# A change to a kernel

A Trainium2 kernel in raw Bass. Each change is traced through the code before it is run; then its result is given, and at the end why.

## The inputs

From the reference program:

~~~python
kernel_name = 'mk_xattn_ffn_d4_seqx_r4_7d67ff'
~~~

The reference program's inputs, by name, type and shape:

~~~text
x: float32 [8, 256, 256]
ctx_1024: float32 [8, 256, 256]
mask_BxS2_bk0: bool [8, 256]
L0_xattn_rms_scale: float32 [256]
L0_xattn_q_w: float32 [4, 256, 64]
L0_xattn_kv_w: float32 [2, 1, 256, 64]
L0_xattn_out_w: float32 [4, 64, 256]
L0_ffn_Wg: float32 [256, 8]
L0_ffn_W1: float32 [8, 256, 512]
L0_ffn_b1: float32 [8, 512]
L0_ffn_W2: float32 [8, 512, 256]
L0_ffn_b2: float32 [8, 256]
L1_xattn_Wq: float32 [256, 256]
L1_xattn_bq: float32 [256]
L1_xattn_Wk: float32 [256, 256]
L1_xattn_bk: float32 [256]
L1_xattn_Wv: float32 [256, 256]
L1_xattn_bv: float32 [256]
L1_xattn_Wo: float32 [256, 256]
L1_xattn_bo: float32 [256]
L1_ffn_gate_W: float32 [256, 8]
L1_ffn_gate_b: float32 [8]
L1_ffn_W1: float32 [8, 256, 512]
L1_ffn_b1: float32 [8, 512]
L1_ffn_W2: float32 [8, 512, 256]
L1_ffn_b2: float32 [8, 256]
L1_ffn_ln_gamma: float32 [256]
L1_ffn_ln_beta: float32 [256]
L2_xattn_ig_kernel: float32 [768, 4]
L2_xattn_ig_bias: float32 [4]
L2_xattn_fg_kernel: float32 [768, 4]
L2_xattn_fg_bias: float32 [4]
L2_xattn_outnorm_weight: float32 [4, 64]
L2_ffn_W_r: float32 [256, 256]
L2_ffn_W_k: float32 [256, 256]
L2_ffn_W_v: float32 [256, 256]
L2_ffn_mu_r: float32 [256]
L2_ffn_mu_k: float32 [256]
L3_xattn_Wq: float32 [256, 256]
L3_xattn_bq: float32 [256]
L3_xattn_Wk: float32 [256, 256]
L3_xattn_bk: float32 [256]
L3_xattn_Wv: float32 [256, 256]
L3_xattn_bv: float32 [256]
L3_xattn_Wo: float32 [256, 256]
L3_xattn_bo: float32 [256]
L3_ffn_router_w: float32 [8, 256]
L3_ffn_router_b: float32 [8]
L3_ffn_W: float32 [8, 256, 512]
L3_ffn_V: float32 [8, 256, 512]
L3_ffn_W_out: float32 [8, 512, 256]
~~~

## The kernel

This version passes the check below. Parts that the changes do not touch are left out, as marked.

~~~python
from contextlib import ExitStack
import numpy as np
import concourse.bass as bass
from concourse import mybir
F32 = mybir.dt.float32
BF16 = mybir.dt.bfloat16
I32 = mybir.dt.int32
U32 = mybir.dt.uint32
U8 = mybir.dt.uint8
ALU = mybir.AluOpType
ACT = mybir.ActivationFunctionType
AX = mybir.AxisListType
P = 128
B, S, D = 8, 256, 256
TPB = S // P
NT = B * TPB
DC = D // P
LN_EPS = 1e-5
E, H = 8, 512
HC = H // P
R = 128
TILES = 2 * B * S // R + E
CAPACITY = 512
# ... lines 24 to 36 left out
def prime(eng, *sems):
    for sem in sems:
        eng.sem_inc(sem, PRIMED)
def semaphores(nc, ctx, name):
    made = []
    def clear():
        nc.clear_and_free_semaphores(made)
        nc.all_engine_barrier(sem_only=True)
    ctx.callback(clear)
    def sem(n):
        made.append(nc.alloc_semaphore(name + n))
        return made[-1]
    return sem
class Programs:
    def __init__(self, sync, gpsimd, scalar, vector, tensor):
        self.sync, self.gpsimd, self.scalar, self.vector, self.tensor = sync, gpsimd, scalar, vector, tensor
def in_one_block(nc, PS, rt, attend, experts):
# ... lines 54 to 57 left out
    with nc.Block() as block:
# ... lines 59 to 67 left out
        def _(act):
            of_attention()
            attend.scalar(act)
            of_experts()
            experts.scalar(act)
        @block.vector
        def _(vector):
            of_attention()
            attend.vector(vector)
            of_experts()
            experts.vector(vector)
        @block.tensor
        def _(pe):
            of_attention()
            attend.tensor(pe)
            of_experts()
            experts.tensor(pe)
class Chain:
    def __init__(self, eng, sem, base=0):
        self.eng, self.sem, self.base, self.n = eng, sem, base, 0
    def __call__(self, ins):
        self.n += 1
        ins.then_inc(self.sem, 1)
        self.eng.wait_ge(self.sem, self.base + self.n)
def bcast(ap, n):
    return ap.unsqueeze(2).to_broadcast([ap.shape[0], ap.shape[1], n])
def layer_norm_stats(vector, X, stats, moments, var_eps, stats_done, ready, eps=LN_EPS):
    for t in range(NT):
        vector.bn_stats(stats[:, t, :], X[:, t, :]).then_inc(stats_done, 1)
    for t in range(NT):
        vector.wait_ge(stats_done, t + 1)
        vector.bn_aggr(moments[:, t, :], stats[:, t, :]).then_inc(stats_done, 1)
    vector.wait_ge(stats_done, 2 * NT)
    vector.tensor_scalar(var_eps[:, :], moments[:, :, 1], eps, None, ALU.add).then_inc(ready, 1)
def layer_norm_root(pool, G, rstd, var_eps, var_ready, rstd_ready):
    pool.wait_ge(var_ready, 1)
    pool.tensor_tensor(rstd[:, :], var_eps[:, :], G.mhalf(NT), ALU.pow).then_inc(rstd_ready, 1)
def over_batches(eng, front, pair, pairs, finish):
    def body(b, q, before, after):
        for g in range(pairs):
            pair(b, q, g, before)
            if before is not None and g in finish:
                finish[g](before, 1 - q)
            if after is not None and g in front:
# ... lines 112 to 115 left out
    with eng.Fori(0, B // 2 - 1) as two:
# ... lines 117 to 119 left out
    body(B - 1, 1, B - 2, None)
    pair(B, 0, 0, B - 1)
    for piece in finish.values():
        piece(B - 1, 1)
# ... lines 124 to 130 stand in the diff
    BEHIND = 3
    LAST = PAIRS * B
    X, PS, name = G.X, G.PS, layer + "_"
    w, vec, w_landed = G.weights["w_" + layer], G.weights["v_" + layer], G.landed[layer]
    sb = lambda n, shape, dt=F32: ctx.enter_context(nc.sbuf_tensor(name + n, shape, dt))
    sem = lambda n: sems(name + n)
# ... lines 137 to 143 stand in the diff
    nmax = sb("nmax", [P, 2, TPB, P])
    vaug = sb("vaug", [P, 2, TPB, HEADS, VW])
    probT = took[:, 0:SLOTS, :, :]
    oT = sb("oT", [P, 4, S])
# ... lines 148 to 154 stand in the diff
    v_done, v_ready = sem("v_done"), sem("v_ready")
    s_done, max_ready = sem("s_done"), sem("max_ready")
    maxT_done, top_ready = sem("maxT_done"), sem("top_ready")
    t_done, prob_ready, pv_done = sem("t_done"), sem("prob_ready"), sem("pv_done")
# ... lines 159 to 161 left out
    bo_added, added = sem("bo_added"), sem("added")
# ... lines 163 to 165 left out
    ps_s, ps_t = [PS[2], PS[3]], [PS[4], PS[5]]
    def place(i):
        return i // 8, i // 4 % 2, 32 * (i % 4)
    def sync_program(sync):
# ... lines 170 to 181 stand in the diff
                    ins = pool.tensor_scalar(xn[:, i, :], X[:, t, :], moments[:, t, 0:1], rstd[:, t:t + 1],
                                             ALU.subtract, ALU.mult)
                ins.then_inc(xn_ready, 1)
# ... lines 185 to 193 stand in the diff
        act.wait_ge(w_landed, 16 * 2)
        act.mul(nbq[:, :], bq, -0.25)
        act.mul(q_scale[:, 0:1], G.const("even16"), -0.25)
        act.mul(q_scale[:, 1:2], G.const("odd16"), -0.25).then_inc(nbq_ready, 1)
        act.wait_ge(nbq_ready, 1)
        def keys(b):
            act.wait_ge(k_done, b + 1)
            after(act, t_done, HEADS * (b - 1))
            for p, rows in enumerate(("even16", "odd16")):
                for c in range(DC):
                    ins = act.activation(k[:, b % 2, p, c, :], ps_q[:, c * S:(c + 1) * S], ACT.Identity,
                                         bias=bk[:, DC * p + c:DC * p + c + 1], scale=G.const(rows))
# ... lines 206 to 235 left out
        for u in range(LAST + PAIRS):
# ... lines 237 to 248 left out
            if s == 4 and b >= 2:
                rt.turned(act, b - 2)
            if s == 6 and b:
                enc_turned(b - 1)
# ... lines 253 to 265 stand in the diff
        def values(b):
            vector.wait_ge(v_done, b + 1)
            after(vector, pv_done, 4 * (b - 1))
# ... lines 269 to 296 left out
        def add(b):
# ... lines 298 to 300 left out
            vector.tensor_tensor(x, ps_q[:, :].rearrange("p (k d) -> p k d", d=D), x, ALU.add).then_inc(added, 1)
        rt.begin(vector)
        values(0)
        for u in range(LAST + PAIRS):
            b, s = divmod(u, PAIRS)
            if s == 0 and b >= 2:
                vector.wait_ge(added, b - 1)
                rt.moments_of(vector, b - 2)
            if u < LAST:
                maximum(2 * u)
            if u % 2 == 0 and 0 <= (u - 2) // 2 < 4 * B:
# ... lines 312 to 317 stand in the diff
                rt.choose(vector, b - 2)
            if s == 5:
                if b + 1 < B:
# ... lines 321 to 326 left out
        vector.wait_ge(added, B)
    def tensor_program(pe):
# ... lines 329 to 342 left out
        def project_k(b):
            pe.wait_ge(ctx_landed[b % 2], 16 * (b // 2 + 1))
            after(pe, q_ready, b + 1 if b else 0)
            project(1, ctxT[:, b % 2, :, :]).then_inc(k_done, 1)
# ... lines 347 to 350 left out
        def project_q(b):
            pe.wait_ge(xnT_ready, b + 1)
            if b:
                after(pe, added, b - 2)
# ... lines 355 to 358 left out
        def project_v(b):
# ... lines 360 to 363 left out
            for i in range(TPB):
                for c in range(DC):
                    ins = pe.matmul(to[:, i * D:(i + 1) * D], ctxT[:, b % 2, c, i * P:(i + 1) * P], w[:, 2, c, :],
# ... lines 367 to 439 left out
        def count_chosen(b):
            pe.wait_ge(k_ready, min(b + 5, B))
            after(pe, added, b + 2)
# ... lines 443 to 447 left out
        def route(b):
            pe.wait_ge(v_ready, min(b + 4, B))
            after(pe, added, b + 1)
# ... lines 451 to 457 left out
        for u in range(LAST + PAIRS):
# ... lines 459 to 480 left out
                if b >= 2:
                    route(b - 2)
                turn_enc(b - 1)
# ... lines 484 to 498 stand in the diff
TOKENS = B * S
ROW = D + 8
TOK, TO, SHARE = D, D + 1, D + 2
LATER = 2 * ROW
class Dispatch:
    def __init__(self, nc, G, ctx, sems, name, layer, joint, capacity=None):
        sb = lambda n, shape, dt=F32: ctx.enter_context(nc.sbuf_tensor(name + n, shape, dt))
        sem = lambda n: sems(name + n)
        self.G, self.joint, self.capacity = G, joint, capacity
        self.W = 1 if joint else 2
        self.w, self.bias = G.weights["w_" + layer], G.weights["b_" + layer]
        self.w_landed = G.landed[layer]
        self.stats, self.moments = sb("stats", [P, NT, 6]), sb("moments", [P, NT, 2])
        self.var_eps, self.rstd = sb("var_eps", [P, NT]), sb("rstd", [P, NT])
        self.xT = sb("xT", [P, 2, DC, S])
        self.logits, self.best = sb("logits", [P, 2, TPB, E]), sb("best", [P, NT, 8])
        self.best_at = sb("best_at", [P, NT, 8], U32)
        self.expert = sb("expert", [P, NT, 2])
        self.chosen = sb("chosen", [P, 2, TPB, 3, E], BF16)
        self.before, self.ones = sb("before", [P, P], BF16), sb("ones", [P, P], BF16)
        self.rank = sb("rank", [P, TPB, self.W, E])
        self.picked = sb("picked", [P, TPB, 2, E])
        self.src = sb("src", [P, NT, ROW])
        self.running = sb("running", [P, self.W, E])
        self.slot = sb("slot", [P, NT, 2])
        self.slots = sb("slots", [P, NT, 2], U32)
        self.tiles, self.tiles_i = sb("tiles", [P, self.W, E]), sb("tiles_i", [P, self.W, E], I32)
        self.first = sb("first", [P, self.W, E])
        self.bounds = sb("bounds", [P, self.W, 3, E], I32)
        self.chain_s, self.ran = sem("chain"), 0
        self.moments_ready, self.rstd_ready, self.xn_ready = sem("moments_ready"), sem("rstd_ready"), sem("xn_ready")
        self.xT_done, self.xT_ready, self.logits_done = sem("xT_done"), sem("xT_ready"), sem("logits_done")
        self.chosen_ready, self.counted, self.placed = sem("chosen_ready"), sem("counted"), sem("placed")
        self.weight, self.total = sb("weight", [P, 2, TPB, E]), sb("total", [P, TPB])
        self.shifted, self.weighed = sem("shifted"), sem("weighed")
        self.logits_read, self.counts_read = sem("logits_read"), sem("counts_read")
        self.scattered, self.ends_ready, self.bounds_ready = sem("scattered"), sem("ends_ready"), sem("bounds_ready")
        self.padded = [[sem(f"padded{n}{e}_") for e in range(E)] for n in range(self.W)]
# ... lines 537 to 545 left out
        vector.tensor_copy(self.before[:, :], self.G.const("before"))
# ... lines 547 to 550 left out
    def moments_of(self, vector, b):
# ... lines 552 to 557 left out
        pair = slice(TPB * b, TPB * (b + 1))
        vector.tensor_scalar(self.var_eps[:, pair], self.moments[:, pair, 1], LN_EPS, None,
                             ALU.add).then_inc(self.moments_ready, 1)
    def root(self, pool, b):
        pair = slice(TPB * b, TPB * (b + 1))
        pool.wait_ge(self.moments_ready, b + 1)
        pool.tensor_tensor(self.rstd[:, pair], self.var_eps[:, pair], self.G.mhalf(TPB), ALU.pow).then_inc(self.rstd_ready, 1)
    def normalize(self, eng, b):
        eng.wait_ge(self.rstd_ready, b + 1)
        for t in (TPB * b, TPB * b + 1):
            ins = eng.tensor_scalar(self.src[:, t, 0:D], self.G.X[:, t, :], self.moments[:, t, 0:1],
                                       self.rstd[:, t:t + 1], ALU.subtract, ALU.mult)
        ins.then_inc(self.xn_ready, 1)
# ... lines 571 to 598 left out
    def choose(self, vector, b):
        pair, q = slice(TPB * b, TPB * (b + 1)), b % 2
# ... lines 601 to 630 left out
        before, ones = self.before[:, :], self.ones[:, :]
# ... lines 632 to 638 left out
    def place(self, vector, b):
        pair, q = slice(TPB * b, TPB * (b + 1)), b % 2
# ... lines 641 to 653 left out
        if self.joint:
            vector.tensor_copy(self.src[:, pair, TO:TO + 1], self.expert[:, pair, 0:1])
        else:
            second = self.slot[:, pair, 1:2]
            vector.tensor_scalar(self.src[:, pair, TO:TO + 1], second, 2.0, 1.0, ALU.mult, ALU.add)
# ... lines 659 to 662 left out
            vector.tensor_tensor(self.src[:, pair, SHARE:SHARE + 2], self.weight[:, q, :, 0:2], bcast(self.total[:, :], 2), ALU.mult)
        vector.tensor_copy(self.slots[:, pair, :], self.slot[:, pair, :]).then_inc(self.placed, 1)
    def scatter(self, pool, b):
        pool.wait_ge(self.placed, b + 1)
        for t in (TPB * b, TPB * b + 1):
            for k in range(2):
                rows = self.G.rows[0 if self.joint or k == 0 else 1]
                pool.indirect_dma_start(rows[:, :], bass.IndirectOffsetOnAxis(self.slots[:, t, k:k + 1], 0),
# ... lines 671 to 674 left out
    def rows(self, n):
        rows = self.G.rows[n]
        return rows.rearrange("(n k) d -> n (k d)", k=2) if n else rows
    def bound(self, vector):
        chain = lambda ins: self.chain(vector, ins)
        region = self.G.const("region").unsqueeze(1).to_broadcast([P, self.W, E])
        tiles, first = self.tiles[:, :, :], self.first[:, :, :]
        vector.wait_ge(self.counts_read, B)
        vector.tensor_copy(self.bounds[:, :, 2, :], self.running[:, :, :]).then_inc(self.ends_ready, 1)
        chain(vector.tensor_tensor(tiles, self.running[:, :, :], region, ALU.subtract))
        if self.capacity:
            chain(vector.tensor_scalar(tiles, tiles, float(self.capacity), None, ALU.min))
        chain(vector.tensor_scalar(tiles, tiles, float(R - 1), 1.0 / R, ALU.add, ALU.mult))
        chain(vector.tensor_scalar(self.tiles_i[:, :, :], tiles, -0.498, None, ALU.add))
        chain(vector.tensor_scalar(tiles, self.tiles_i[:, :, :], 1.0, None, ALU.max))
        for k in range(self.W):
            ins = vector.tensor_tensor_scan(self.first[:, k, :], self.G.const("ones")[:, 0:E], self.tiles[:, k, :], 0.0,
# ... lines 692 to 694 left out
        chain(vector.tensor_tensor(first, first, tiles, ALU.subtract))
        chain(vector.scalar_tensor_tensor(out=tiles, in0=region, scalar=1.0 / R, in1=first, op0=ALU.mult, op1=ALU.subtract))
        vector.tensor_copy(self.bounds[:, :, 1, :], tiles).then_inc(self.bounds_ready, 1)
    def pad(self, eng, n, pads, experts):
        for e in experts:
            at = eng.value_load(self.bounds[0:1, n, 2, e:e + 1], min_val=0, max_val=SPARE - R)
            eng.dma_start(self.rows(n)[bass.ds(at, R), :], pads[e % 2][:, :]).then_inc(self.padded[n][e], 16)
class Pass:
    def __init__(self, sem, p):
        s = lambda n: sem(f"{n}{p}_")
        self.x_landed, self.xT_done, self.xT_ready = s("x_landed"), s("xT_done"), s("xT_ready")
        self.h_done, self.hT_ready = s("h_done"), [s("hT0_ready"), s("hT1_ready")]
        self.gate_ready, self.gated = s("gate_ready"), s("gated")
# ... lines 708 to 714 stand in the diff
    HALVES = ((0, 1), (2, 3))
    X, PS = G.X, G.PS
    sb = lambda m, shape, dt=F32: ctx.enter_context(nc.sbuf_tensor(name + m, shape, dt))
    sem = lambda n: sems(name + n)
    up = [[sb(f"up{q}{i}", [P, DC, H]) for i in range(UP)] for q in range(WB)]
# ... lines 720 to 731 stand in the diff
    biases_landed, affine_landed = sem("biases_landed"), sem("affine_landed")
    weights_landed = [sem(f"weights{q}_landed") for q in range(WB)]
    shifted, weight_ready, share_s = sem("shifted"), sem("weight_ready"), sem("shares")
    took_landed = [sem(f"took{t}_landed") for t in range(NT)]
    added, stats_done = [sem("first_added"), sem("both_added")], sem("stats_done")
# ... lines 737 to 744 left out
    def ends_of(eng, p):
        return [eng.value_load(rt.bounds[0:1, p, 0, e:e + 1], min_val=0, max_val=TILES) for e in range(E)]
# ... lines 747 to 750 left out
    def rows_of(eng, p, e):
        start = eng.value_load(rt.bounds[0:1, p, 1, e:e + 1], min_val=0, max_val=E * CAP_TILES)
        return lambda j: rt.rows(p)[bass.ds(((j + start).with_bounds(min_val=0, max_val=E * CAP_TILES - 1)) * R, R), :]
    def all_stored(eng, at, count):
        pairs = (count + 1) >> 1
        for k in range(2):
            eng.wait_ge(at.stored[k], 16 * (k + 1) + 16 * pairs)
            eng.sem_inc(went_on, 1)
    def gain(pool, b):
        pair = slice(TPB * b, TPB * (b + 1))
        pool.wait_ge(scaled, b + 1)
# ... lines 762 to 768 stand in the diff
                    continue
                if k == 0:
                    vector.wait_ge(took_landed[t], 16)
                else:
# ... lines 773 to 784 stand in the diff
            vector.wait_ge(z_root, b + 1)
            for t in (TPB * b, TPB * b + 1):
                ins = vector.tensor_scalar(took[:, t, 1, :], took[:, t, 0, :], z_moments[:, t, 0:1], z_rstd[:, t:t + 1],
                                           ALU.subtract, ALU.mult)
            ins.then_inc(scaled, 1)
        def add(b):
# ... lines 791 to 793 left out
            vector.tensor_tensor(x, x, took[:, TPB * b:TPB * (b + 1), 1, :], ALU.add)
        for b in range(B):
            pair = slice(TPB * b, TPB * (b + 1))
            for t in (TPB * b, TPB * b + 1):
                vector.wait_ge(took_landed[t], 16)
                ins = vector.bn_stats(z_stats[:, t, :], took[:, t, 0, :])
            ins.then_inc(stats_done, 1)
            if b >= 2:
                add(b - 2)
            vector.wait_ge(stats_done, 2 * b + 1)
            for t in (TPB * b, TPB * b + 1):
                ins = vector.bn_aggr(z_moments[:, t, :], z_stats[:, t, :])
            ins.then_inc(stats_done, 1)
            vector.wait_ge(stats_done, 2 * b + 2)
            vector.tensor_scalar(z_var[:, pair], z_moments[:, pair, 1], LN_EPS, None, ALU.add).then_inc(z_ready, 1)
# ... lines 809 to 813 left out
    def sync_program(sync):
        for n in range(WB - 1):
            load(sync, n)
        if biases is not None:
            sync.dma_start(b1[:, :, :].rearrange("p e c -> p (e c)"), biases[0]).then_inc(biases_landed, 16)
            sync.dma_start(b2[:, :, :].rearrange("p e d -> p (e d)"), biases[1]).then_inc(biases_landed, 16)
        if BOOST:
            sync.dma_start(gamma_beta[:, :, :].rearrange("p i d -> p (i d)"), affine).then_inc(affine_landed, 16)
# ... lines 822 to 824 left out
        for p, at in enumerate(passes):
# ... lines 826 to 832 left out
            def tiles(e, lo, hi):
                sync.wait_ge(rt.padded[p][e], 16)
                rows = rows_of(sync, p, e) if e else first
                with sync.Fori(lo, hi) as j:
                    sync.wait_ge(at.xT_ready, PRIMED + j)
                    sync.dma_start(xt[:, 0:width[p]], rows(j)).then_inc(at.x_landed, 16)
            count = each_expert(ends, tiles)
# ... lines 840 to 846 stand in the diff
            sync.dma_start(took[:, t, :, :].rearrange("p k d -> p (k d)"),
                           G.yout[2 * P * t:2 * P * (t + 1), :].rearrange("(p k) d -> p (k d)", k=2)).then_inc(took_landed[t], 16)
        if out_rows is not None:
            for b in range(B):
                pair = slice(TPB * b, TPB * (b + 1))
                sync.wait_ge(added[1], TPB * (b + 1))
                sync.dma_start(out_rows[:, pair, :], X[:, pair, :]).then_inc(out_stored, 16)
            sync.wait_ge(out_stored, 16 * B)
        sync.wait_ge(passes[-1].x_landed, PRIMED + 16 * count + 16)
        sync.sem_inc(went_on, 1)
    def gpsimd_program(pool):
        for p, at in enumerate(passes):
            for i, k in enumerate((0, 1, 1)):
                at_row = 2 * TOKENS + (3 + 3 * p + i) * R
                pool.dma_start(G.yout[at_row:at_row + R, :], X[:, 0, :]).then_inc(at.stored[k], 16)
        rt.root(pool, B - 1)
# ... lines 863 to 869 left out
        for p, at in enumerate(passes):
            away, width = (G.rows[1], ROW) if BOOST and p == 0 else (G.yout, D)
# ... lines 872 to 878 left out
            with pool.Fori(0, (count + 1) >> 1) as j:
                for k in range(2):
                    pool.wait_ge(at.y_ready, PRIMED + 2 * j + k + 1)
                    pool.sem_inc(went_on, 1)
                    if k:
                        pool.wait_ge(at.stored[1], 32 + 16 * j)
                        pool.sem_inc(went_on, 1)
                    pool.indirect_dma_start(away[:, :], bass.IndirectOffsetOnAxis(to[:, k:k + 1], 0),
                                            (z if p else y)[:, k, 0:width], None).then_inc(at.stored[k], 16)
        if BOOST:
            for b in range(B):
                pair = slice(TPB * b, TPB * (b + 1))
                pool.wait_ge(z_ready, b + 1)
                pool.tensor_tensor(z_rstd[:, pair], z_var[:, pair], G.mhalf(TPB), ALU.pow).then_inc(z_root, 1)
# ... lines 893 to 895 left out
    def load(eng, n):
        q, e = n % WB, n % E
        for i in reversed(range(UP)):
            eng.dma_start(up[q][i][:, :, :], weights[i][e].rearrange("(c p) n -> p c n", p=P)).then_inc(weights_landed[q], 16)
        eng.dma_start(down[q][:, :, :], weights[UP][e].rearrange("(c p) n -> p c n", p=P)).then_inc(weights_landed[q], 16)
# ... lines 901 to 937 left out
    def vector_program(vector):
        def lay_pads():
            lo, _ = CONST["pads"]
            trash, none, beside = (G.consts[:, lo + k:lo + k + 1] for k in range(3))
            tiles = [pad for of in pads for pad in of]
# ... lines 943 to 984 left out
        for p, at in enumerate(passes):
# ... lines 986 to 1008 left out
            def expert(e, lo, hi):
                with vector.Fori(lo, hi) as j:
                    if GLU:
# ... lines 1012 to 1014 left out
                        vector.tensor_tensor(flat(hT), ps_h[1][:, :], flat(gate), ALU.mult).then_inc(at.gated, 1)
                        vector.wait_ge(at.gated, PRIMED + j + 1)
                        vector.wait_ge(at.h_done, PRIMED + 2 * j + 2)
                        for i, (m, _) in enumerate(HALVES):
                            part = flat(hT)[:, m * R:(m + 2) * R]
                            vector.tensor_tensor(part, ps_h[0][:, m * R:(m + 2) * R], part, ALU.mult).then_inc(at.hT_ready[i], 1)
                    else:
# ... lines 1022 to 1024 left out
                        for m in HALVES[1]:
                            ins = vector.tensor_scalar(hT[:, m, :], ps_h[1][:, (m - 2) * R:(m - 1) * R],
# ... lines 1027 to 1042 left out
                    if GLU:
                        vector.tensor_copy(out_to(y), ps_y[:, 0:D]).then_inc(at.y_ready, 1)
                    elif p:
                        vector.tensor_tensor(y2[:, :], ps_y[:, 0:D], b2[:, e, :], ALU.add).then_inc(at.summed, 1)
                        vector.wait_ge(at.summed, PRIMED + j + 1)
# ... lines 1048 to 1051 left out
                    else:
                        vector.tensor_tensor(out_to(y), ps_y[:, 0:D], b2[:, e, :], ALU.add).then_inc(at.y_ready, 1)
            count = each_expert(ends, expert)
            vector.wait_ge(at.y_ready, PRIMED + count)
# ... lines 1056 to 1062 stand in the diff
        rt.count(pe, B - 2)
        rt.turn(pe, B - 1)
        rt.route(pe, B - 1)
        rt.count(pe, B - 1)
        pe.wait_ge(rt.bounds_ready, 1)
        for p, at in enumerate(passes):
            prime(pe, at.xT_done, at.h_done, at.y_done)
            ends = ends_of(pe, p)
            def transposes(j):
                pe.wait_ge(at.x_landed, PRIMED + 16 * j + 16)
                pe.wait_ge(at.xT_ready, PRIMED + j)
                for c in range(DC):
                    to = ps_t[:, c * R:(c + 1) * R]
# ... lines 1076 to 1082 left out
            def expert(e, lo, hi):
# ... lines 1084 to 1086 left out
                with pe.Fori(lo, hi) as j:
                    pe.wait_ge(at.xT_ready, PRIMED + j + 1)
                    for i in reversed(range(UP)):
                        for m in range(HC):
                            into = ps_h[i][:, m * R:(m + 1) * R] if GLU else ps_h[m // 2][:, m % 2 * R:(m % 2 + 1) * R]
# ... lines 1092 to 1094 left out
                            if GLU and m == HC - 1 or not GLU and m % 2:
# ... lines 1096 to 1098 left out
                    for i, half in enumerate(HALVES):
                        pe.wait_ge(at.hT_ready[i], PRIMED + j + 1)
                        for m in half:
                            ins = pe.matmul(ps_y[:, 0:D], hT[:, m, :], down[q][:, m, :], start=m == 0, stop=m == HC - 1)
                    ins.then_inc(at.y_done, 1)
            each_expert(ends, expert)
    return Programs(sync_program, gpsimd_program, scalar_program, vector_program, tensor_program)
# ... lines 1106 to 1123 stand in the diff
    with ExitStack() as ctx:
        sems, took = shared(nc, ctx, "l3_")
        rt = Dispatch(nc, G, ctx, sems, "r3_", "route3", True, CAPACITY)
        attend = mha_block(nc, G, ctx, sems, took, "mha3", a["ctxT"], rt)
        experts = moe_block(nc, G, ctx, sems, took, "f3_", rt, (a["W_3"], a["V_3"], a["Wout_3"]), None, capacity=CAPACITY,
                            over_all=False, out_rows=G.out_rows)
        in_one_block(nc, G.PS, rt, attend, experts)
MASK_FILL = 1e30
def l0_attention(nc, G, ctx, sems, took, a, rt):
    HEADS, DH, HALF = 4, 64, 32
    RMS_EPS = 1e-6
    X, PS, name = G.X, G.PS, "a0_"
    sb = lambda n, shape, dt=F32: ctx.enter_context(nc.sbuf_tensor(name + n, shape, dt))
    sem = lambda n: sems(name + n)
    w, wk, wv, gain = (G.weights[n] for n in ("w_att0", "wk_att0", "wv_att0", "gain_att0"))
    context = sb("context", [P, NT, D])
    mask, fill = sb("mask", [P, B, S], U8), sb("fill", [P, B, S], BF16)
    kept = took[:, 8:12, :, :].rearrange("p a i s -> p (a i) s")
    share = sb("share", [P, P], BF16)
    stats, moments = sb("stats", [P, NT, 6]), sb("moments", [P, NT, 2])
# ... lines 1144 to 1146 left out
    xn, cn, xnT, cnT = (took[:, at, :, :] for at in range(12, 16))
# ... lines 1148 to 1151 left out
    prob, probT = took[:, 0:HEADS, :, :], took[:, HEADS:2 * HEADS, :, :]
# ... lines 1153 to 1163 left out
    encT_ready, out_done, added = sem("encT_ready"), sem("out_done"), sem("added")
    ps_x, ps_k, ps_o, ps_p, ps_s = PS[0], PS[1], PS[2], PS[3], PS[4:8]
    def sync_program(sync):
        def load(b, c):
            pair = slice(TPB * b, TPB * (b + 1))
            sync.dma_start(X[:, pair, :], G.x_rows[:, pair, :]).then_inc(x_in[b], 16)
            if c:
                sync.dma_start(context[:, pair, :], G.ctx_rows[:, pair, :]).then_inc(c_in[b], 16)
        load(0, False)
        G.keep(sync, "att0")
        for b in range(1, B):
            load(b, True)
# ... lines 1176 to 1178 left out
        for layer in KEPT:
# ... lines 1180 to 1182 left out
    def gpsimd_program(pool):
        def roots(b):
            pool.wait_ge(squares_ready, b + 1)
            pool.tensor_tensor(factors[:, b, :], squares[:, b, :], G.mhalf(2 * TPB), ALU.pow).then_inc(factors_ready, 1)
# ... lines 1187 to 1197 left out
    def scalar_program(act):
# ... lines 1199 to 1201 left out
        act.dma_start(mask[:, :, :].rearrange("p b s -> p (b s)"), a["kept"].to_broadcast([P, B * S])).then_inc(mask_in, 16)
        def normalize(b):
            act.wait_ge(c_in[b], 16)
            act.wait_ge(factors_ready, b + 1)
            after(act, xT_done, b)
            for i in range(TPB):
                ins = act.activation(cn[:, i, :], context[:, TPB * b + i, :], ACT.Copy,
                                     scale=factors[:, b, TPB + i:TPB + i + 1])
            ins.then_inc(cn_ready, 1)
# ... lines 1211 to 1243 left out
        act.copy(kept[:, :, :], mask[:, :, :]).then_inc(kept_ready, 1)
# ... lines 1245 to 1275 left out
    def vector_program(vector):
        step = Chain(vector, chain_s)
        vector.memset(share[:, :], 1.0 / HALF).then_inc(share_ready, 1)
        def moments_in(b):
            pair = slice(TPB * b, TPB * (b + 1))
# ... lines 1281 to 1294 left out
            vector.scalar_tensor_tensor(out=squares[:, b, TPB:2 * TPB], in0=square[:, :], scalar=RMS_EPS,
                                        in1=c_moments[:, pair, 1], op0=ALU.add, op1=ALU.add).then_inc(squares_ready, 1)
        def normalize(b):
            vector.wait_ge(factors_ready, b + 1)
            after(vector, xT_done, b)
            for i in range(TPB):
                t = TPB * b + i
                ins = vector.tensor_scalar(xn[:, i, :], X[:, t, :], moments[:, t, 0:1], factors[:, b, i:i + 1],
                                           ALU.subtract, ALU.mult)
            ins.then_inc(xn_ready, 1)
# ... lines 1305 to 1328 left out
        def add(b):
            vector.wait_ge(out_done, b + 1)
            x = X[:, TPB * b:TPB * (b + 1), :]
            vector.tensor_tensor(x, ps_o[:, :].rearrange("p (i d) -> p i d", d=D), x, ALU.add).then_inc(added, 1)
        moments_in(0)
        vector.wait_ge(G.landed["att0"], 16 * 4)
# ... lines 1335 to 1342 left out
        vector.tensor_scalar(fill[:, :, :], kept[:, :, :], -MASK_FILL, MASK_FILL, ALU.mult, ALU.add).then_inc(fill_ready, 1)
# ... lines 1344 to 1348 left out
        for w_ in range(B + 1):
# ... lines 1350 to 1369 left out
            if 0 < w_ < B:
                vector.wait_ge(added, w_)
# ... lines 1372 to 1378 left out
        vector.wait_ge(added, B)
    def tensor_program(pe):
# ... lines 1381 to 1418 left out
        def scores(b):
# ... lines 1420 to 1422 left out
            for i in range(TPB):
                for part in (None, 0, 1):
                    for h in range(HEADS):
                        rows, to = slice(HALF * h, HALF * (h + 1)), ps_s[h][:, i * S:(i + 1) * S]
# ... lines 1427 to 1509 left out
def l2_attention(nc, G, a):
# ... lines 1511 to 1515 left out
    X, PS, name = G.X, G.PS, "a2_"
    BIG = 3.0e38
    with ExitStack() as ctx:
        sb = lambda n, shape, dt=F32: ctx.enter_context(nc.sbuf_tensor(name + n, shape, dt))
        sem = semaphores(nc, ctx, name)
        gates_w, gate_bias, out_gain = (G.weights[n] for n in ("gates_2", "gate_bias_2", "out_gain_2"))
        ctxT = sb("ctxT", [P, B, DC, S])
        stats, moments = sb("stats", [P, NT, 6]), sb("moments", [P, NT, 2])
        var_eps, rstd = sb("var_eps", [P, NT]), sb("rstd", [P, NT])
# ... lines 1525 to 1536 left out
        mean, root = sb("mean", [P, TPB * HEADS]), sb("root", [P, TPB * HEADS])
        context, context_landed = sb("context", [P, NT, D]), sem("context_landed")
        ctx_landed, zeros_ready, vaug_s = sem("ctx_landed"), sem("zeros_ready"), sem("vaug_ready")
        stats_done, var_ready, rstd_ready = sem("stats_done"), sem("var_ready"), sem("rstd_ready")
# ... lines 1541 to 1547 left out
        scaled_ready, gained, added = sem("scaled_ready"), sem("gained"), sem("added")
# ... lines 1549 to 1554 left out
        def _(sync):
            sync.dma_start(ctxT[:, :, :, :].rearrange("p b c s -> p (b c) s"),
                           a["ctxT"].rearrange("b (c p) s -> p (b c) s", p=P)).then_inc(ctx_landed, 16)
            sync.dma_start(context[:, :, :], G.ctx_rows).then_inc(context_landed, 16)
        @block.gpsimd
        def _(pool):
# ... lines 1561 to 1579 left out
            def mask(b, n):
                pool.wait_ge(cT_ready, PRIMED + HEADS * b + n + 1)
                for at in (0, S):
                    part = cT[:, n % 2, at:at + P]
                    ins = pool.tensor_tensor(part, part, G.const("upto"), ALU.mult)
                ins.then_inc(masked_ready, 1)
            def pair(b, q, n, before):
# ... lines 1587 to 1590 left out
            def root_of(b, q):
                pool.wait_ge(var2_ready, PRIMED + b + 1)
                pool.tensor_tensor(root[:, :], root[:, :], G.const("half")[:, 0:TPB * HEADS], ALU.pow).then_inc(root_ready, 1)
            def add(b, q):
# ... lines 1595 to 1599 left out
                pool.tensor_tensor(x, x, h[:, :, :], ALU.add).then_inc(added, 1)
# ... lines 1601 to 1624 left out
        def _(vector):
            prime(vector, xn_ready, xnT_ready, gates_ready, chain_s, expo_ready, cT_ready, h_ready, var2_ready, scaled_ready)
            layer_norm_stats(vector, X, stats, moments, var_eps, stats_done, var_ready)
            vector.wait_ge(G.landed["mlstm"], 16 * 3)
            vector.tensor_tensor(gates_w[:, 1, :, :], gates_w[:, 1, :, :], gates_w[:, 2, :, :], ALU.add).then_inc(gates_summed, 1)
            vector.wait_ge(rstd_ready, 1)
            def normalize(b):
                vector.wait_ge(xT_done, PRIMED + b)
                for k in range(TPB):
                    ins = vector.tensor_scalar(xn[:, k, :], X[:, TPB * b + k, :], moments[:, TPB * b + k, 0:1],
                                               rstd[:, bass.ds(TPB * b + k, 1)], ALU.subtract, ALU.mult)
                ins.then_inc(xn_ready, 1)
# ... lines 1637 to 1688 left out
            def pair(b, q, n, before):
# ... lines 1690 to 1696 left out
            def outputs(b, q):
# ... lines 1698 to 1707 left out
                vector.wait_ge(added, PRIMED + b)
# ... lines 1709 to 1715 left out
            def variance(b, q):
# ... lines 1717 to 1719 left out
                vector.tensor_scalar(root[:, :], root[:, :], 1.0 / DH, 1e-6, ALU.mult, ALU.add).then_inc(var2_ready, 1)
                vector.sem_inc(chain_s, 1)
            def scale(b, q):
                vector.wait_ge(root_ready, PRIMED + b + 1)
                vector.tensor_tensor(by_head(h), by_head(h), bcast(root[:, :], DH), ALU.mult).then_inc(scaled_ready, 1)
            over_batches(vector, {}, pair, HEADS, {1: outputs, 2: variance, 3: scale})
        @block.tensor
        def _(pe):
# ... lines 1728 to 1787 left out
            def pair(b, q, n, before):
# ... lines 1789 to 1809 left out
def l2_ffn(nc, G, a):
    X, PS, name = G.X, G.PS, "f2_"
    with ExitStack() as ctx:
        sb = lambda n, shape, dt=F32: ctx.enter_context(nc.sbuf_tensor(name + n, shape, dt))
        sem = semaphores(nc, ctx, name)
        w, mu = sb("w", [P, 3, DC, D]), sb("mu", [P, 2, DC])
        stats, moments = sb("stats", [P, NT, 6]), sb("moments", [P, NT, 2])
        var_eps, rstd = sb("var_eps", [P, NT]), sb("rstd", [P, NT])
# ... lines 1818 to 1824 left out
        landed, zero_ready = sem("landed"), sem("zero_ready")
        stats_done, var_ready, rstd_ready = sem("stats_done"), sem("var_ready"), sem("rstd_ready")
        step_s, out_s, added = sem("steps"), sem("out"), sem("added")
# ... lines 1828 to 1832 left out
        def _(sync):
            for i in range(3):
                sync.dma_start(w[:, i, :, :], a["w_mix"][i].rearrange("(c p) n -> p c n", p=P)).then_inc(landed, 16)
            sync.dma_start(mu[:, :, :].rearrange("p i c -> p (i c)"), a["mu_mix"]).then_inc(landed, 16)
# ... lines 1837 to 1862 left out
        def _(vector):
# ... lines 1864 to 1866 left out
            vector.wait_ge(landed, 16 * 4)
            vector.wait_ge(rstd_ready, 1)
# ... lines 1869 to 1886 left out
            def body(b, q, more):
# ... lines 1888 to 1891 left out
                vector.wait_ge(added, PRIMED + b)
# ... lines 1893 to 1896 left out
                vector.tensor_tensor(x, x, out[:, :, :], ALU.add).then_inc(added, 1)
# ... lines 1898 to 1900 left out
        def _(pe):
            prime(pe, xT_done, k_done, r_done, v_done)
            ident = G.const("ident")
            pe.wait_ge(landed, 16 * 4)
# ... lines 1905 to 1939 left out
class Shared:
    def __init__(self, X, consts, PS):
        self.X, self.consts, self.PS = X, consts, PS
# ... lines 1943 to 1945 left out
    def mhalf(self, n):
        return self.const("half")[:, 0:n]
KEPT = {"att0": (("gain_att0", [DC]), ("wk_att0", [DC, P]), ("wv_att0", [DC, 64]), ("w_att0", [2, DC, D])),
        "route0": (("w_route0", [DC, E]), ("b_route0", [E])),
        "mha1": (("w_mha1", [4, DC, D]), ("v_mha1", [4 * DC + 2 * D])),
# ... lines 1951 to 1954 left out
def build(nc, a, out):
    x_rows = a["x"].rearrange("b (k p) d -> p (b k) d", p=P)
    out_rows = out.rearrange("b (k p) d -> p (b k) d", p=P)
    with ExitStack() as ctx:
        X = ctx.enter_context(nc.sbuf_tensor("X", [P, NT, D], F32))
        consts = ctx.enter_context(nc.sbuf_tensor("consts", [P, CONSTS], F32))
# ... lines 1961 to 1970 stand in the diff
            for n, shape in parts:
                G.weights[n] = ctx.enter_context(nc.sbuf_tensor("kept_" + n, [P] + shape, F32))
        G.out_rows, G.out_written = out_rows, False
        G.rows = [nc.dram_tensor(f"rows{i}", ((i + 1) * (SPARE + 2 * R), ROW), F32, kind="Internal").ap() for i in range(2)]
        G.yout = nc.dram_tensor("yout", (2 * TOKENS + 9 * R, D), F32, kind="Internal").ap()
        G.x_rows, G.ctx_rows = x_rows, a["ctx"].rearrange("b (k p) d -> p (b k) d", p=P)
        def keep(eng, layer):
            for n, shape in KEPT[layer]:
                to, source = G.weights[n], a[n]
                if len(shape) == 3:
                    to, source = to[:, :, :, :].rearrange("p i c n -> p (i c) n"), source.rearrange("i (c p) n -> p (i c) n", p=P)
                elif len(shape) == 2:
# ... lines 1983 to 1985 left out
                eng.dma_start(to, source).then_inc(G.landed[layer], 16)
        G.keep = keep
        for layer in LAYERS:
            layer(nc, G, a)
        with nc.Block() as block:
            @block.sync
            def _(sync):
                if not G.out_written:
                    sync.dma_start(out_rows, X[:, :, :]).then_inc(stored, 16)
                    sync.wait_ge(stored, 16)
# ... lines 1996 to 2003 stand in the diff
)
def constants():
    c = np.zeros((P, CONSTS), np.float32)
# ... lines 2007 to 2043 left out
def kernel(**inputs):
# ... lines 2045 to 2048 left out
    rows = lambda a: np.broadcast_to(a.reshape(1, -1), (P, a.size))
    chunks = lambda a: T(a.reshape(-1, P))
    cat = lambda *a: np.ascontiguousarray(np.concatenate(a, axis=1))
    laid = {"x": i["x"], "consts": constants(), "ctx": i["ctx_1024"],
            "ctxT": np.ascontiguousarray(i["ctx_1024"].transpose(0, 2, 1))}
# ... lines 2054 to 2059 left out
    for n in "13":
        part = lambda m: by_feature(i[f"L{n}_xattn_{m}"]) if m[1] in "qk" else i[f"L{n}_xattn_{m}"]
# ... lines 2062 to 2096 left out
~~~

## The check

Each version is built for the chip and then run in the instruction-level simulator with its race detector on. The run must end, and the outputs must be finite and agree with the reference within bounds. A version can fail by a data race, a semaphore race, a deadlock, NaN or inf, wrong values, a read of memory that it has not written, or a refusal by the build. The simulator fills memory that was never written with NaN and refuses most reads of bytes that still belong to an earlier tile. The race detector takes semaphore waits and drains, with what follows from them, as order. Queue order serves between TensorE's matmuls and transposes, except in the row-tile case below; on another engine it does not order a compute instruction's write after an earlier compute instruction's read, whatever the distance. It also counts as data races, when nothing orders them, two engines on one PSUM bank and 32-partition quadrant, reads included; two matmuls from different row tiles of one tiling mode into one bank and quadrant; and two Pool instructions in which different Q7 cores both read or both write the same 16 partitions, the cores being counted from each operand's start partition. A wait on an engine's compute instruction covers its earlier compute instructions. Most reads of SBUF or PSUM bytes last written under another tensor's name are refused, padding included.

## Change 1, to the kernel above

~~~diff
--- before.py
+++ after.py
@@ -124,7 +124,7 @@
 def after(eng, sem, count):
     if count > 0:
         eng.wait_ge(sem, count)
-def mha_block(nc, G, ctx, sems, took, layer, ctx_t, rt):
+def mha_block(nc, G, ctx, sems, took, layer, ctx_t, rt, incoming=None):
     HEADS, DH = 16, D // 16
     VW, SLOTS = 32, 8
     PAIRS = HEADS // 2
@@ -137,7 +137,8 @@
     nbq = sb("nbq", [P, 2 * DC])
     q_scale = sb("q_scale", [P, 2])
     ctxT = sb("ctxT", [P, 2, DC, S])
-    stats, moments, var_eps, rstd = G.stats, G.moments, G.var_eps, sb("rstd", [P, NT])
+    stats, moments = sb("stats", [P, NT, 6]), sb("moments", [P, NT, 2])
+    var_eps, rstd = sb("var_eps", [P, NT]), sb("rstd", [P, NT])
     xn, xnT = sb("xn", [P, TPB, D]), sb("xnT", [P, DC, S])
     q = sb("q", [P, 2, 2, DC, S])
     q_top, k = (took[:, at:at + 4, :, :].rearrange("p (r i) c s -> p r i c s", i=2) for at in (8, 12))
@@ -148,7 +149,8 @@
     rsum = sb("rsum", [P, TPB, HEADS])
     enc, encT = sb("enc", [P, TPB, D]), sb("encT", [P, DC, S])
     ctx_landed = [sem("ctx0_landed"), sem("ctx1_landed")]
-    stats_done, var_ready, rstd_ready = sem("stats_done"), sem("var_ready"), sem("rstd_ready")
+    arrived_s, summed = sem("arrived"), sem("summed")
+    var_ready, rstd_ready = sem("var_ready"), sem("rstd_ready")
     nbq_ready, ones_ready, zeros_ready = sem("nbq_ready"), sem("ones_ready"), sem("zeros_ready")
     xn_ready, xT_done, xnT_ready = sem("xn_ready"), sem("xT_done"), sem("xnT_ready")
     k_done, k_ready, q_done, q_ready = sem("k_done"), sem("k_ready"), sem("q_done"), sem("q_ready")
@@ -170,12 +172,20 @@
         for b in range(B):
             after(sync, v_done, b - 1)
             sync.dma_start(ctxT[:, b % 2, :, :], ctx_t[b].rearrange("(c p) n -> p c n", p=P)).then_inc(ctx_landed[b % 2], 16)
+            if incoming and b >= 2:
+                sync.wait_ge(summed, b - 1)
+                incoming.load(sync, b)
     def gpsimd_program(pool):
-        layer_norm_root(pool, G, rstd, var_eps, var_ready, rstd_ready)
-        pool.wait_ge(rstd_ready, 1)
         pool.wait_ge(w_landed, 16 * 2)
         for b in range(B + 3):
+            if b >= 4:
+                rt.root(pool, b - 4)
+                rt.normalize(pool, b - 4)
             if b < B:
+                pair = slice(TPB * b, TPB * (b + 1))
+                pool.wait_ge(var_ready, b + 1)
+                pool.tensor_tensor(rstd[:, pair], var_eps[:, pair], G.mhalf(TPB), ALU.pow).then_inc(rstd_ready, 1)
+                pool.wait_ge(rstd_ready, b + 1)
                 after(pool, xT_done, b)
                 for i in range(TPB):
                     t = TPB * b + i
@@ -185,9 +195,6 @@
                 pool.wait_ge(xn_ready, b + 1)
                 x = X[:, TPB * b:TPB * (b + 1), :]
                 pool.tensor_tensor(x, x, bo.unsqueeze(1).to_broadcast([P, TPB, D]), ALU.add).then_inc(bo_added, 1)
-            if b >= 4:
-                rt.root(pool, b - 4)
-                rt.normalize(pool, b - 4)
             if b >= 5:
                 rt.scatter(pool, b - 5)
     def scalar_program(act):
@@ -253,13 +260,40 @@
             if s == 7 and b >= 2 and not rt.joint:
                 rt.weigh(act, b - 2)
     def vector_program(vector):
-        if G.moments_made:
-            vector.sem_inc(var_ready, 1)
-        else:
-            layer_norm_stats(vector, X, stats, moments, var_eps, stats_done, var_ready)
-        G.moments_made = False
+        arrived = [0]
+        def arrive(b, part):
+            tiles, pair = (TPB * b, TPB * b + 1), slice(TPB * b, TPB * (b + 1))
+            after(vector, arrived_s, arrived[0])
+            if part < 2:
+                if not incoming:
+                    return
+                if part == 0:
+                    vector.wait_ge(incoming.landed[b % 2], 16 * (b // 2 + 1))
+                for i, t in enumerate(tiles):
+                    ins = vector.scalar_tensor_tensor(out=X[:, t, :], in0=incoming.ring[:, b % 2, i, part, :],
+                                                      scalar=incoming.share[:, part, t:t + 1], in1=X[:, t, :],
+                                                      op0=ALU.mult, op1=ALU.add)
+                if part:
+                    ins.then_inc(summed, 1)
+                    vector.wait_ge(summed, b + 1)
+                    return
+            elif part == 2:
+                for t in tiles:
+                    ins = vector.bn_stats(stats[:, t, :], X[:, t, :])
+            elif part == 3:
+                for t in tiles:
+                    ins = vector.bn_aggr(moments[:, t, :], stats[:, t, :])
+            else:
+                vector.tensor_scalar(var_eps[:, pair], moments[:, pair, 1], LN_EPS, None, ALU.add).then_inc(var_ready, 1)
+                return
+            ins.then_inc(arrived_s, 1)
+            arrived[0] += 1
+        for part in range(5):
+            arrive(0, part)
         vector.memset(nmax[:, :, :, :], 0.0).then_inc(zeros_ready, 1)
         vector.memset(vaug[:, :, :, :, :], 1.0).then_inc(ones_ready, 1)
+        for part in range(5):
+            arrive(1, part)
         vector.wait_ge(w_landed, 16 * 2)
         vector.wait_ge(zeros_ready, 1)
         vector.wait_ge(ones_ready, 1)
@@ -312,6 +346,8 @@
                 top((u - 2) // 2)
             if u < LAST:
                 maximum(2 * u + 1)
+            if b + 2 < B and 1 <= s <= 5:
+                arrive(b + 2, s - 1)
             if s == 3 and b >= 3:
                 rt.place(vector, b - 3)
             if s == 6 and b >= 2:
@@ -484,15 +520,6 @@
             if s == 7 and b:
                 project_out(b - 1)
     return Programs(sync_program, gpsimd_program, scalar_program, vector_program, tensor_program)
-def moments_step(vector, X, stats, moments, step, made, stats_done):
-    if 0 <= step - 2 < NT:
-        t = step - 2
-        vector.wait_ge(made, t + 1)
-        vector.bn_stats(stats[:, t, :], X[:, t, :]).then_inc(stats_done, 1)
-    if 0 <= step - 3 < NT:
-        t = step - 3
-        vector.wait_ge(stats_done, max(2 * t, 1))
-        vector.bn_aggr(moments[:, t, :], stats[:, t, :]).then_inc(stats_done, 1)
 CAP_TILES = B * S // R + 1
 REGION = CAP_TILES * R
 SPARE = E * REGION
@@ -708,7 +735,7 @@
         self.y_done, self.y_ready, self.stored = s("y_done"), s("y_ready"), [s("stored0"), s("stored1")]
         self.based, self.summed = s("based"), s("summed")
         self.marked = s("marked")
-def moe_block(nc, G, ctx, sems, took, name, rt, weights, biases, capacity=None, over_all=True, affine=None, out_rows=None):
+def moe_block(nc, G, ctx, sems, took, name, rt, weights, biases, capacity=None, over_all=True, affine=None, out_rows=None, leaving=None):
     GLU, BOOST = biases is None, affine is not None
     UP = len(weights) - 1
     WB = 3
@@ -720,12 +747,12 @@
     down = [sb(f"down{q}", [P, HC, D]) for q in range(WB)]
     b1, b2 = sb("b1", [P, E, HC]), sb("b2", [P, E, D])
     xt, xT = sb("xt", [P, LATER if BOOST else ROW]), sb("xT", [P, DC, R])
-    hT, gate = sb("hT", [P, HC, R]), sb("gate", [P, HC, R])
+    hT, gate = sb("hT", [P, HC, R]), sb("gate", [P, HC, R]) if GLU else None
     y, z, y2 = sb("y", [P, 2, ROW]), sb("z", [P, 2, D]), sb("y2", [P, D])
     half, base = sb("half", [P, P]), sb("base", [P, 2, D])
     marks, to = sb("marks", [P, TILES + 1, 4]), sb("to", [P, 2], U32)
     weight, total = sb("weight", [P, NT, 8]), sb("total", [P, NT])
-    share, kept = sb("share", [P, 2, NT]), sb("kept", [P, NT, 2])
+    share, kept = leaving.share if leaving else sb("share", [P, 2, NT]), sb("kept", [P, NT, 2])
     gamma_beta = sb("gamma_beta", [P, 2, D])
     z_stats, z_moments = sb("z_stats", [P, NT, 6]), sb("z_moments", [P, NT, 2])
     z_var, z_rstd = sb("z_var", [P, NT]), sb("z_rstd", [P, NT])
@@ -762,7 +789,7 @@
         pool.tensor_tensor(took[:, pair, 1, :], took[:, pair, 1, :],
                            gamma_beta[:, 0, :].unsqueeze(1).to_broadcast([P, TPB, D]), ALU.mult).then_inc(gained, 1)
     def combine(vector):
-        for step in range(NT + 3):
+        for step in range(NT + 1):
             for behind, k in ((0, 0), (1, 1)):
                 t = step - behind
                 if not 0 <= t < NT:
@@ -773,12 +800,6 @@
                     vector.wait_ge(added[0], t + 1)
                 vector.scalar_tensor_tensor(out=X[:, t, :], in0=took[:, t, k, :], scalar=share[:, k, t:t + 1],
                                             in1=X[:, t, :], op0=ALU.mult, op1=ALU.add).then_inc(added[k], 1)
-            if out_rows is None:
-                moments_step(vector, X, G.stats, G.moments, step, added[1], stats_done)
-        if out_rows is None:
-            vector.wait_ge(stats_done, 2 * NT)
-            vector.tensor_scalar(G.var_eps[:, :], G.moments[:, :, 1], LN_EPS, None, ALU.add)
-            G.moments_made = True
     def fuse(vector):
         def finish(b):
             pair = slice(TPB * b, TPB * (b + 1))
@@ -840,7 +861,10 @@
             sync.wait_ge(at.xT_ready, PRIMED + count)
             sync.dma_start(xt[:, 0:width[p]], rt.rows(p)[0:R, :]).then_inc(at.x_landed, 16)
             all_stored(sync, at, count)
-        for t in range(NT):
+        if leaving:
+            for b in range(2):
+                leaving.load(sync, b)
+        for t in () if leaving else range(NT):
             if BOOST:
                 sync.dma_start(took[:, t, 0, :], G.yout[P * t:P * (t + 1), :]).then_inc(took_landed[t], 16)
                 continue
@@ -1056,7 +1080,7 @@
             vector.sem_inc(at.y_ready, 1)
         if BOOST:
             fuse(vector)
-        else:
+        elif not leaving:
             combine(vector)
     def tensor_program(pe):
         pe.wait_ge(rt.w_landed, 32)
@@ -1106,18 +1130,32 @@
 def shared(nc, ctx, name):
     sems = semaphores(nc, ctx, name)
     return sems, ctx.enter_context(nc.sbuf_tensor(name + "took", [P, NT, 2, D], F32))
-def l0(nc, G, a):
+class Handed:
+    def __init__(self, nc, G, ctx, sems):
+        self.yout = G.yout
+        self.ring = ctx.enter_context(nc.sbuf_tensor("ring", [P, 2, TPB, 2, D], F32))
+        self.share = ctx.enter_context(nc.sbuf_tensor("ring_share", [P, 2, NT], F32))
+        self.landed = [sems(f"ring{r}_landed") for r in range(2)]
+    def load(self, eng, b):
+        rows = self.yout[2 * S * b:2 * S * (b + 1), :].rearrange("(i p k) d -> p i (k d)", i=TPB, k=2)
+        eng.dma_start(self.ring[:, b % 2, :, :, :].rearrange("p i k d -> p i (k d)"), rows).then_inc(self.landed[b % 2], 16)
+def l0_and_l1(nc, G, a):
+    with ExitStack() as ctx:
+        handed = Handed(nc, G, ctx, semaphores(nc, ctx, "l01_"))
+        l0(nc, G, a, handed)
+        l1(nc, G, a, handed)
+def l0(nc, G, a, handed):
     with ExitStack() as ctx:
         sems, took = shared(nc, ctx, "l0_")
         rt = Dispatch(nc, G, ctx, sems, "r0_", "route0", True)
         attend = l0_attention(nc, G, ctx, sems, took, a, rt)
-        experts = moe_block(nc, G, ctx, sems, took, "f0_", rt, (a["W1_0"], a["W2_0"]), (a["b1_0"], a["b2_0"]))
+        experts = moe_block(nc, G, ctx, sems, took, "f0_", rt, (a["W1_0"], a["W2_0"]), (a["b1_0"], a["b2_0"]), leaving=handed)
         in_one_block(nc, G.PS, rt, attend, experts)
-def l1(nc, G, a):
+def l1(nc, G, a, handed):
     with ExitStack() as ctx:
         sems, took = shared(nc, ctx, "l1_")
         rt = Dispatch(nc, G, ctx, sems, "r1_", "route1", False)
-        attend = mha_block(nc, G, ctx, sems, took, "mha1", a["ctxT"], rt)
+        attend = mha_block(nc, G, ctx, sems, took, "mha1", a["ctxT"], rt, handed)
         experts = moe_block(nc, G, ctx, sems, took, "f1_", rt, (a["W1_1"], a["W2_1"]), (a["b1_1"], a["b2_1"]), affine=a["affine1"])
         in_one_block(nc, G.PS, rt, attend, experts)
 def l3(nc, G, a):
@@ -1961,10 +1999,6 @@
         PS = [ctx.enter_context(nc.psum_tensor(f"bank{i}", [P, 512], F32)) for i in range(8)]
         stored = ctx.enter_context(nc.semaphore("stored"))
         G = Shared(X, consts, PS)
-        G.moments_made = False
-        G.stats = ctx.enter_context(nc.sbuf_tensor("x_stats", [P, NT, 6], F32))
-        G.moments = ctx.enter_context(nc.sbuf_tensor("x_moments", [P, NT, 2], F32))
-        G.var_eps = ctx.enter_context(nc.sbuf_tensor("x_var_eps", [P, NT], F32))
         G.weights, G.landed = {}, {}
         for layer, parts in KEPT.items():
             G.landed[layer] = ctx.enter_context(nc.semaphore(f"weights_{layer}_landed"))
@@ -1996,8 +2030,7 @@
                 for layer, parts in KEPT.items():
                     sync.wait_ge(G.landed[layer], 16 * len(parts))
 LAYERS = (
-    l0,
-    l1,
+    l0_and_l1,
     l2_attention,
     l2_ffn,
     l3,
~~~

### Trace

1. The diff in order.
 - `mha_block` gains `incoming`. `stats`, `moments` and `var_eps` become local, `stats_done` goes, and `arrived_s` and `summed` come.
 - sync: a ring load after each ctxT load from b = 2.
 - pool: `layer_norm_root` becomes a per-b `pow`, and `rt.root`/`rt.normalize` move ahead of the xn work.
 - vector: the whole-layer statistics become `arrive(b, part)`, called for b = 0, 1 up front and for b+2 at s = 1..5.
 - `moments_step` is removed.
 - `moe_block` gains `leaving`. `gate` becomes GLU only, `share` may be `leaving.share`, the `combine` tail is cut, two ring loads replace the took loads, and `combine` is skipped.
 - `Handed`: `ring` [P,2,2,2,256], `ring_share` and two semaphores. `l0_and_l1` wraps both layers.
 - `G.stats`, `G.moments`, `G.var_eps` and `moments_made` are removed.

2. Layout of the ring. The old load put `G.yout[2 * P * t:2 * P * (t + 1)]`, row 2p+k, into `took[:, t, k]`. The new one takes 512 rows from 512b as `(i p k) d -> p i (k d)`. Row 512b + 256i + 2p + k equals 256(2b+i) + 2p + k, so t = 2b+i. `arrive` uses `tiles` = (2b, 2b+1), `ring[:, b % 2, i, part, :]` and `share[:, part, t:t + 1]`. Both sides have dims 128, 2, 512. The values match the removed l0 `combine`, k = 0 before k = 1.

3. Are the expert rows complete before the ring loads? l0 is joint and has one pass. `all_stored` waits for `16 * (k + 1) + 16 * pairs`: one lead store on `stored[0]` and two on `stored[1]`, plus every pair's. The sync queue passes these waits before `leaving.load(sync, 0)` and `(sync, 1)`. The lead stores read `X[:, 0, :]`, so the later vector write of X[:, 0] follows them through stored, the ring load and `landed[0]`.

4. Ring semaphores and reuse. landed[0] counts b = 0, 2, 4, 6 at 16, 32, 48, 64; the wait is `16 * (b // 2 + 1)`, which gives 16 for b = 0, 32 for b = 2 and 64 for b = 7 on landed[1]. Can two loads share one semaphore in flight, the hazard the Trainium skill's DMA page describes? Load b starts after `sync.wait_ge(summed, b - 1)`. For b = 2 that is summed ≥ 1, which part 1 of b = 0 posts after the vector passed landed[0] ≥ 16 and after both part reads. Load 7 waits for 6, meaning b = 5 is consumed. One load per slot is in flight, and the reuse is ordered. The semaphores and `ring` belong to the outer ExitStack, so closing l0 neither clears nor frees them.

5. Vector chain inside `arrive`. Part 0 for b = 0: `arrived[0]` is 0, two scalar_tensor_tensor instructions, then the common tail posts arrived_s = 1. Part 1 waits 1, accumulates, posts summed = 1 and waits for it. Part 2 waits arrived 1, runs bn_stats and posts 2. Part 3 waits 2 and posts 3. Part 4 waits 3 and posts var_ready = 1. For b = 1 the counts are 4, 5, 6; for b = 7, 22 to 24. Every read after write has a wait; the skill's Vector page says that the DRAIN alone does not make one safe, even on one engine. In l3 parts 0 and 1 return, and arrived ends at 16. Operands are SBUF fp32 starting at partition 0 with a [P,1] scalar.

6. Pool consumers. Iteration b waits `var_ready, b + 1`, writes `rstd[:, pair]`, waits `rstd_ready, b + 1`, then reads X, moments and rstd. The var_ready increment stands behind bn_stats, bn_aggr and the sums, so the later bias write to X also follows the vector's reads. Later `arrive` calls touch other tiles: at loop iteration b they touch pair b+2, while `rt.moments_of` reads pair b-2.

7. Does moving `rt.root(pool, b - 4)` forward make a cycle? It needs `moments_of(b-4)`, issued by the vector at iteration b-2, s = 0. The xn work of pool iteration b needs `arrive(b)` part 4 at vector iteration b-2, s = 5, which is later on the same queue. The move therefore adds no later requirement. The old order would have held `normalize` behind s = 5 while `rt.turned(act, b - 2)` sits at s = 4. Pool 4 wants moments_of(0) at vector u = 16, then var_ready 5 at u = 21. The last, pool 10, wants moments_of(6) at u = 64; the vector loop runs to 71.

8. Is xn for b early enough for TensorE? `project_q(b)` waits `added, b - 2` for the shared bank, while `project_out(b-1)` comes at iteration b, s = 7; this places project_q(b) in iteration b-1, before s = 7. `arrive(b)` ends at iteration b-2, s = 5. The printed waits leave spare pairs, though the call lines 459 to 480 are left out. For b = 1 the up-front `arrive(1)` serves.

9. Sync supply. `arrive(b+2)` at iteration b, s = 1 waits for ring load b+2, behind `after(sync, v_done, b + 1)` and summed ≥ b+1. The latter was posted at iteration b-2, or up front. v(b) is complete because `values(0)` precedes the loop and later values come at s = 5 of the iteration before. For b = 0 the load needs v_done 1 and summed 1, both available. For b = 5 the load of 7 needs v_done 6 and summed 6. No circular wait appears.

10. `leaving.share`. The vector computes it in left-out lines; the old `combine` read it with no share wait of its own, so the producer's wait stands outside `combine`. Its new readers are on the same engine in the next block, after l0's clear and its `all_engine_barrier`, and the ring storage keeps its name.

11. DRAM reuse. l1 stores to yout in pass 1, which follows statistics of every pair and hence all ring landings. Its lead stores go to rows from 2*TOKENS on, outside the 4096 rows loaded.

12. Removed items. `combine` with `range(NT + 1)` still reaches t = 15 at step 16 for k = 1, and l3's stores wait on `added[1]`. `gate` is None for l0 and l1; the printed uses stand under `if GLU`. The conditional in each tuple binds only to its own element. `layer_norm_stats` and `layer_norm_root` remain for l2. No printed line still names G.stats or moments_made.

13. Space. l1 gains 8192 + 128 for the ring and loses 2048 for gate, with 576 bytes of statistics moved from global to local. l3 carries a doubled `up` and keeps gate without the ring. The total cannot be formed from the printed lines.

14. Forecast: no fault was reached. The riskiest new access is the ring overwrite from sync, closed by `sync.wait_ge(summed, b - 1)`; next is the pool reorder, closed by step 7. What remains is in unseen call sites and the space total. A pass is expected.

Verdict before the run: it passes the check (chance of passing: 83 in 100).

### Result

The version passed the check. It also gave the right result on a Trainium2 chip.

## Why change 1 passed

A near version deadlocked:

~~~text
DeadlockException: Deadlock detected!
simulate(): machine quiescent with 14 timeline(s) still parked — deadlock:
  Core 0: PE waits for PL, PL waits for DVE, DVE waits for PE.
  The program has branches, so an instruction said to be still to come may never run.
  Core 0: PE is stuck at I-9851 (Matmult, kernel.py:604): l1_r1_xn_ready (Sem113) is 0 and must be >= 1. PL I-4988 (TensorScalarPtr, kernel.py:595) would add 1, but comes 7 instructions after I-4977, where PL is stuck; 7 more instructions would add to it.
[cut]
~~~

From that version to this one:

~~~diff
--- before.py
+++ after.py
@@ -179,4 +179,7 @@
         pool.wait_ge(w_landed, 16 * 2)
         for b in range(B + 3):
+            if b >= 4:
+                rt.root(pool, b - 4)
+                rt.normalize(pool, b - 4)
             if b < B:
                 pair = slice(TPB * b, TPB * (b + 1))
@@ -193,7 +196,4 @@
                 x = X[:, TPB * b:TPB * (b + 1), :]
                 pool.tensor_tensor(x, x, bo.unsqueeze(1).to_broadcast([P, TPB, D]), ALU.add).then_inc(bo_added, 1)
-            if b >= 4:
-                rt.root(pool, b - 4)
-                rt.normalize(pool, b - 4)
             if b >= 5:
                 rt.scatter(pool, b - 5)
~~~

The weakest place is the pool loop. `pool.wait_ge(var_ready, b + 1)` now makes iteration b wait for vector work done pair by pair. For b = 4 the fifth `var_ready` comes from `arrive(4, 4)`, at vector iteration 2, s = 5. `rt.normalize(pool, 0)` also stands in pool iteration 4, but needs only `rt.moments_of(vector, 0)`, from vector iteration 2, s = 0. This version issues `rt.root` and `rt.normalize` before that wait, so routing pair 0 does not depend on the later arrival.

The near version put them after the xn work. Its message has PE stuck on `l1_r1_xn_ready` ≥ 1, with the adding TensorScalarPtr 7 instructions behind the one where PL is stuck. PL waits for DVE, and DVE waits for PE. PL's wait is the `var_ready` one for b = 4: it is the only wait on the vector that the moved lines now precede. The semaphore DVE waits on is not named; it is likely some score or transpose result that PE would issue after the stuck Matmult. Seven more increments would follow, pairs 1 to 7.

In the kernel before the change the late position was harmless: one `layer_norm_root` made all of `rstd` before the loop, so no iteration waited for the vector there. The rule, from the code and the message: an engine executes its queue in order, so a wait delays everything behind it.

The trace in hindsight. Step 7 decided it: it placed `moments_of(0)` at u = 16 and `var_ready` 5 at u = 21, and saw that the old order "would have held `normalize` behind s = 5". Both numbers recount correctly, as does the last trip at u = 64 of 71. It named the scalar engine's `rt.turned` as the party held; the message shows PE, on the same routing xn.

Step 8 guessed where `project_q` is called, step 10 rested on the unprinted computation of `share`, and step 13 could not form the space total. The pass settles that the build found space and that these orders hold in the simulator; the chip run also gave the right result.

To carry over. When a whole-layer precomputation becomes a per-step wait on an in-order queue, list what stands behind that wait in the same iteration, and check whether the engine being waited for needs any of it first, through other engines too.
